# A change to a kernel

A Trainium2 kernel in raw Bass. Each change is traced through the code before it is run; then its result is given, and at the end why.

## The inputs

From the reference program:

~~~python
kernel_name = 'mk_macaron_d1_jaxref_r8_023bc1'
_drawn_inputs = setup_inputs
def setup_inputs(seed: int=0):
    np.random.seed(seed)
    _w = jnp.asarray
    def _L0_attn_setup():
        import jax, jax.numpy as jnp
        import numpy as np
        KEY_DIM = 16
        key = jax.random.key(seed)
        k1, k2, k3, k4, k5 = jax.random.split(key, 5)
        B, N, D, H, KD, VD = (2, 256, 128, 16, 16, 64)
        return {'x': jax.random.normal(k1, (B, N, D), dtype=jnp.float32), 'query_proj': jax.random.normal(k2, (H, KD, D), dtype=jnp.float32) * 0.02, 'key_proj': jax.random.normal(k3, (H, KD, D), dtype=jnp.float32) * 0.02, 'value_proj': jax.random.normal(k4, (H, VD, D), dtype=jnp.float32) * 0.02, 'output_proj': jax.random.normal(k5, (D, H, VD), dtype=jnp.float32) * 0.02}
    _L0_attn_in = _L0_attn_setup()
    def _L0_ffn_setup():
        import jax, jax.numpy as jnp
        import numpy as np
        NS, L, H = (8, 256, 128)
        M, E, K = (512, 8, 2)
        EPS = 1e-09
        key = jax.random.key(seed)
        ks = jax.random.split(key, 5)
        s = 0.02
        return {'x': jax.random.normal(ks[0], (NS, L, H), jnp.float32), 'Wr': jax.random.normal(ks[1], (H, E), jnp.float32) * s, 'br': jnp.zeros((E,), jnp.float32), 'W1': jax.random.normal(ks[2], (E, H, M), jnp.float32) * s, 'b1': jnp.zeros((E, M), jnp.float32), 'W2': jax.random.normal(ks[3], (E, M, H), jnp.float32) * s, 'b2': jnp.zeros((E, H), jnp.float32)}
    _L0_ffn_in = _L0_ffn_setup()
    _d = {'L0_attn_x': _L0_attn_in['x'], 'L0_attn_query_proj': _L0_attn_in['query_proj'], 'L0_attn_key_proj': _L0_attn_in['key_proj'], 'L0_attn_value_proj': _L0_attn_in['value_proj'], 'L0_attn_output_proj': _L0_attn_in['output_proj'], 'L0_ffn_Wr': _L0_ffn_in['Wr'], 'L0_ffn_br': _L0_ffn_in['br'], 'L0_ffn_W1': _L0_ffn_in['W1'], 'L0_ffn_b1': _L0_ffn_in['b1'], 'L0_ffn_W2': _L0_ffn_in['W2'], 'L0_ffn_b2': _L0_ffn_in['b2']}
    _x0 = _d['L0_attn_x']
    _d['L0_attn_x'] = jax.random.normal(jax.random.fold_in(jax.random.key(seed), 1), (2, 1024, 128), dtype=_x0.dtype)
    del _x0
    return _d
def setup_inputs(seed=0):
    import zlib
    import numpy as np
    out = dict(_drawn_inputs(seed))
    spreads = {'L0_ffn_br': (0.0, 0.1), 'L0_ffn_b1': (0.0, 0.469), 'L0_ffn_b2': (0.0, 0.1)}
    factors = {'L0_attn_query_proj': 8.0,
     'L0_attn_key_proj': 8.0,
     'L0_attn_value_proj': 8.0,
     'L0_attn_output_proj': 8.0}
    for name, (base, spread) in spreads.items():
        noise = np.random.default_rng([zlib.crc32(name.encode()), seed]).standard_normal(out[name].shape)
        drawn = base * np.exp(spread * noise) if base else spread * noise
        out[name] = jnp.asarray(drawn.astype(out[name].dtype))
    for name, factor in factors.items():
        out[name] = (out[name] * factor).astype(out[name].dtype)
    return out
~~~

## The kernel

This version passes the check below. Parts that the changes do not touch are left out, as marked.

~~~python
import concourse.bass as bass
from concourse import mybir
from contextlib import ExitStack
F32 = mybir.dt.float32
F32R = mybir.dt.float32r
ALU = mybir.AluOpType
ACT = mybir.ActivationFunctionType
AX = mybir.AxisListType
P = 128
D = 128
B, N = 2, 1024
TOK = B * N
NT = TOK // P
GR = TOK // 512
TPG = NT // GR
E, M = 8, 512
MC = M // P
H, KD, VD = 16, 16, 64
PAIRS = H // 2
QUADS = H // 4
MT = N // P
LN_EPS = 1e-5
EPS = 1e-9
SCALE = float(KD) ** -0.5
PARTS = 4
C_ID, C_TIE = 0, P
C_W = P + E * E
def macaron_kernel(nc, x, cst, wqk, wv, wo, wr, br, w1, b1, w2, b2, out):
    ctx = ExitStack()
    with ctx:
        def sem(name):
            return ctx.enter_context(nc.semaphore(name))
        def sb(name, shape, dt, stack=ctx):
            return stack.enter_context(nc.sbuf_tensor(name, shape, dt))
        ps = ctx.enter_context(nc.psum_tensor("ps", [P, 8 * 512], F32))
        def bank(b, n=1):
            return ps[:, b * 512:(b + n) * 512]
        xt = sb("xt", [P, NT, D], F32)
        xhi = sb("xhi", [P, TOK], F32R)
        xlo = sb("xlo", [P, TOK], F32R)
        xn = sb("xn", [P, 2, TPG, D], F32)
        consts = sb("consts", [P, C_W], F32)
        ident = consts[:, C_ID:C_ID + P]
        tie = consts[:, C_TIE:C_TIE + E * E]
        stats = sb("stats", [P, NT, 6], F32)
        mv = sb("mv", [P, NT, 2], F32)
        rstd = sb("rstd", [P, NT], F32)
# ... lines 48 to 52 left out
        b2_sb = sb("b2_sb", [P, E], F32)
        ffn = ExitStack()
        xf = sb("xf", [P, TOK], F32, ffn)
        acc = sb("acc", [P, TOK], F32, ffn)
        w1raw = sb("w1raw", [P, 2, M], F32, ffn)
        w2raw = sb("w2raw", [P, 2, MC * D], F32, ffn)
        w1hi = sb("w1hi", [P, 2, M], F32R, ffn)
# ... lines 60 to 73 left out
        gT = sb("gT", [P, P], F32, ffn)
        cge = sb("cge", [P, NT, E, E], F32, ffn)
        cgt = sb("cgt", [P, NT, E, E], F32, ffn)
        ffn.close()
        att = ExitStack()
        V = sb("V", [P, NT, H * VD], F32, att)
        early = ExitStack()
        wqkraw = sb("wqkraw", [P, 4 * P], F32, early)
        wqkhi = sb("wqkhi", [P, 4 * P], F32R, early)
        wqklo = sb("wqklo", [P, 4 * P], F32R, early)
        wvraw = sb("wvraw", [P, H * VD], F32, early)
        wvhi = sb("wvhi", [P, H * VD], F32R, early)
        wvlo = sb("wvlo", [P, H * VD], F32R, early)
        sthi = sb("sthi", [P, 4, 512], F32R, early)
        stlo = sb("stlo", [P, 4, 512], F32R, early)
        early.close()
        RING = 4
        ef = sb("ef", [P, RING, N], F32, att)
        ehi = sb("ehi", [P, RING, N], F32R, att)
        elo = sb("elo", [P, RING, N], F32R, att)
        efn = sb("efn", [P, 2, N], F32, att)
        qs = sb("qs", [P, 2, N], F32R, att)
        ks = sb("ks", [P, 2, 2, N], F32R, att)
        vs = sb("vs", [P, RING, 2 * VD], F32R, att)
        vsn = sb("vsn", [P, 2, VD], F32, att)
        oT = sb("oT", [P, 2, N], F32, att)
        wo_sb = sb("wo_sb", [P, 4, D], F32, att)
        nmax = sb("nmax", [P, 8], F32, att)
        esum = sb("esum", [P, 8], F32, att)
        rsum = sb("rsum", [P, 8], F32, att)
        aT = sb("aT", [P, TOK], F32, att)
        att.close()
        qkd = nc.dram_tensor("qk_parts", [2, 2, H, KD, TOK], F32, kind="Internal").ap()
        gd = [nc.dram_tensor(f"gates{f}", [P, P], F32, kind="Internal").ap() for f in range(2)]
        x_v = x.rearrange("b n d -> (b n) d").rearrange("(g t p) d -> g p t d", g=GR, p=P)
        out_v = out.rearrange("b n d -> (b n) d").rearrange("(g t p) d -> g p t d", g=GR, p=P)
        s_x = [sem(f"s_x{g}") for g in range(GR)]
# ... lines 111 to 127 left out
        norms = [Norm(0, None), Norm(1, acc), Norm(2, aT), Norm(3, acc)]
        def back_pe(pe, n, g):
            if g >= 2:
                pe.wait_ge(n.res, g - 1)
            for t in range(TPG):
                at = (g * TPG + t) * P
                last = nc.tensor.transpose(bank(g % 2)[:, t * P:(t + 1) * P], n.src[:, at:at + P], ident)
            last.then_inc(n.back, 1)
        def residual_dve(dve, n, g):
            dve.wait_ge(n.back, g + 1)
            xg = xt[:, g * TPG:(g + 1) * TPG, :]
            nc.vector.tensor_tensor(xg, xg, bank(g % 2).rearrange("p (t d) -> p t d", d=D), ALU.add).then_inc(n.res, 1)
        def norm_pe(pe, n):
            if n.src is not None:
                for g in range(GR):
                    back_pe(pe, n, g)
            for g in range(GR):
                pe.wait_ge(n.xn, g + 1)
                if g >= 2:
                    pe.wait_ge(n.lo, g - 1)
                for t in range(TPG):
                    last = nc.tensor.transpose(bank(6 + g % 2)[:, t * P:(t + 1) * P], xn[:, g % 2, t, :], ident)
                last.then_inc(n.fwd, 1)
        def norm_act(act, n):
            for g in range(GR):
                cols = slice(g * 512, (g + 1) * 512)
                act.wait_ge(n.fwd, g + 1)
                if n.k != 1:
                    nc.scalar.activation(xf[:, cols], bank(6 + g % 2), ACT.Copy).then_inc(n.x32, 1)
                nc.scalar.activation(xhi[:, cols], bank(6 + g % 2), ACT.Copy).then_inc(n.hi, 1)
        def norm_pool(pool, n):
            for g in range(GR):
                r = rstd[:, g * TPG:(g + 1) * TPG]
                pool.wait_ge(n.mv, g + 1)
                nc.gpsimd.tensor_scalar(r, mv[:, g * TPG:(g + 1) * TPG, 1], LN_EPS, None, ALU.add).then_inc(n.eps, 1)
                pool.wait_ge(n.eps, g + 1)
                nc.gpsimd.tensor_tensor(r, r, mhalf[:, :], ALU.pow).then_inc(n.rstd, 1)
        def norm_dve(dve, n):
            def statistics(g):
                if n.src is None:
                    dve.wait_ge(s_x[g], 16)
                else:
                    residual_dve(dve, n, g)
                    dve.wait_ge(n.res, g + 1)
                for t in range(g * TPG, (g + 1) * TPG):
                    last = nc.vector.bn_stats(stats[:, t, :], xt[:, t, :])
                last.then_inc(n.st, 1)
                dve.wait_ge(n.st, g + 1)
                for t in range(g * TPG, (g + 1) * TPG):
                    last = nc.vector.bn_aggr(mv[:, t, :], stats[:, t, :])
                last.then_inc(n.mv, 1)
            def scaled(g):
                dve.wait_ge(n.rstd, g + 1)
                if g >= 2:
                    dve.wait_ge(n.fwd, g - 1)
                for t in range(TPG):
                    a = g * TPG + t
                    last = nc.vector.tensor_scalar(xn[:, g % 2, t, :], xt[:, a, :], mv[:, a, 0:1], rstd[:, a:a + 1],
                                                   ALU.subtract, ALU.mult)
                last.then_inc(n.xn, 1)
            def low(g):
                cols = slice(g * 512, (g + 1) * 512)
                dve.wait_ge(n.hi, g + 1)
                nc.vector.tensor_tensor(xlo[:, cols], bank(6 + g % 2), xhi[:, cols].bitcast(F32),
                                        ALU.subtract).then_inc(n.lo, 1)
            for g in range(GR + 2):
                if g < GR:
                    statistics(g)
                if 0 <= g - 1 < GR:
                    scaled(g - 1)
                if g >= 2:
                    low(g - 2)
        class Ffn:
            def __init__(self, f, n):
                self.f, self.n = f, n
# ... lines 203 to 232 left out
        def load_bias(q, F, e, u):
            q.dma_start(b1_sb[:, u, :], b1[bass.ds(e, 1), :, :].rearrange("a p n -> (a p) n")).then_inc(F.b1[u], 16)
        def ffn_sync(sp, F):
            for e in range(2):
                load_expert(sp, F, e, e)
                load_bias(sp, F, e, e)
            sp.wait_ge(F.gTs, 1)
            sp.dma_start(gd[F.f], gT[:, :]).then_inc(F.gd, 16)
            sp.wait_ge(F.gd, 16)
            for e in range(2):
# ... lines 243 to 252 left out
            def body(i, last):
                for s in range(2 * GR):
                    if not (last and s == 2 * GR - 1):
                        front(i, s + 1)
                    back(i, s)
# ... lines 258 to 300 left out
            def body(i, last):
                for s in range(2 * GR):
                    for mc in range(MC):
                        if not (last and s == 2 * GR - 1):
                            hidden(i, s + 1, mc)
                        output(i, s, mc)
# ... lines 307 to 309 left out
        def ffn_act(act, F):
            act.wait_ge(F.sh, 1)
            nc.scalar.activation(pr[:, :, :], pr[:, :, :], ACT.Exp).then_inc(F.ex, 1)
            def weights(i, u):
                nc.scalar.activation(w1hi[:, u, :], w1raw[:, u, :], ACT.Copy)
                nc.scalar.activation(w2hi[:, u, :], w2raw[:, u, :], ACT.Copy).then_inc(F.whi, 1)
            act.wait_ge(F.w[0], 32)
            weights(0, 0)
            def front(i, s):
                u = s // GR % 2
                if s % GR == 0:
                    act.wait_ge(F.b1[u], i * 16 + (s // (2 * GR) + 1) * 16)
                for mc in range(MC):
                    act.wait_ge(F.h, i * 32 + (4 * s + mc + 1))
                    act.wait_ge(F.lo, i * 32 + (4 * s + mc + 1))
                    nc.scalar.activation(hf[:, mc, :], bank(mc), ACT.Gelu,
                                         bias=b1_sb[:, u, mc:mc + 1]).then_inc(F.gelu, 1)
# ... lines 327 to 334 left out
        def ffn_pool(pool, F):
            nc.gpsimd.memset(acc[:, :], 0.0).then_inc(F.acc0, 1)
            def weights(u):
                nc.gpsimd.tensor_tensor(w1lo[:, u, :], w1raw[:, u, :], w1hi[:, u, :].bitcast(F32), ALU.subtract)
                nc.gpsimd.tensor_tensor(w2lo[:, u, :], w2raw[:, u, :], w2hi[:, u, :].bitcast(F32),
                                        ALU.subtract).then_inc(F.wready, 1)
            pool.wait_ge(F.whi, 1)
            weights(0)
            pool.wait_ge(F.acc0, 1)
            def body(i, last):
                for s in range(2 * GR):
                    tt = s % GR
                    pool.wait_ge(F.scaled, i * 8 + (s + 1 + S0))
                    a = acc[:, tt * 512:(tt + 1) * 512]
                    nc.gpsimd.tensor_tensor(a, a, ysc[:, s % 2, :], ALU.add).then_inc(F.acc, 1)
                    if tt == 0 and next_expert(i, s + 1):
                        pool.wait_ge(F.whi, i * 2 + (s // GR + 2))
                        weights((s // GR + 1) % 2)
# ... lines 353 to 395 left out
            def front(i, s):
                dve.wait_ge(F.y, i * 8 + (s + Y0 - 1))
                for mc in range(MC):
                    dve.wait_ge(F.gelu, i * 32 + (4 * s + mc + 1))
                    nc.vector.tensor_copy(hhi[:, s % 2, mc, :], hf[:, mc, :]).then_inc(F.hi, 1)
                    dve.wait_ge(F.hi, i * 32 + (4 * s + mc + 1))
                    nc.vector.tensor_tensor(hlo[:, s % 2, mc, :], hf[:, mc, :], hhi[:, s % 2, mc, :].bitcast(F32),
                                            ALU.subtract).then_inc(F.lo, 1)
# ... lines 404 to 413 left out
        s_wv = sem("s_wv")
        s_wqk = sem("s_wqk")
        s_whi = sem("s_whi")
        s_wlo = sem("s_wlo")
        s_qk = sem("s_qk")
        s_qkhi = sem("s_qkhi")
        s_qklo = sem("s_qklo")
        s_st = [sem(f"s_st{u}") for u in range(4)]
        s_v = sem("s_v")
        s_va = sem("s_va")
        s_vd = sem("s_vd")
        s_k0 = sem("s_k0")
        s_a0 = sem("s_a0")
        s_pair = [sem(f"s_pair{u}") for u in range(2)]
# ... lines 428 to 432 left out
        s_lo = sem("s_lo")
# ... lines 434 to 437 left out
        s_av = sem("s_av")
# ... lines 439 to 443 left out
        STEPS = 4 * MT
        PST = 2 * MT
        WHOLE = 1
        SPLIT = [0, 2, 3]
        def step(i, b, s):
            return i * STEPS + (b * QUADS * STEPS + s)
        def is_whole(s):
            return s % 4 == WHOLE
# ... lines 452 to 458 left out
        def wait_slot(eng, i, b, s):
            if is_whole(s):
                back = 8
            else:
                back = 6 if s % 4 == 2 else 5
            eng.wait_ge(s_av, step(i, b, s + (AV0 + 1 - back)))
        LEAD = 6
# ... lines 466 to 469 left out
        OUT_SLOT = (LEAD - 2) % 3
        def steps_back(r):
            return {LEAD: 2, LEAD + 1: 2, LEAD + 6: 2, LEAD + 7: 2, LEAD + 8: 5}.get(r, 3)
        def quads(eng, b, body):
            with eng.Fori(0, QUADS - 1) as i:
                body(i, b)
            body(QUADS - 1, b)
        def placed(i, b, s):
            if s >= STEPS and isinstance(i, int) and i == QUADS - 1:
                i, b, s = 0, b + 1, s - STEPS
            return (i, b, s) if b < B else None
        def pair(i, b, p):
            return i * 2 + (b * PAIRS + p)
        def head(i, b, h):
            return i * 4 + (b * H + h)
        UNITS = [(what, hg, g) for g in range(GR) for what in range(2) for hg in range(2)]
        def att_sync(sp):
            sp.wait_ge(norms[1].res, GR)
            sp.dma_start(wqkraw[:, :], wqk).then_inc(s_wqk, 16)
            sp.dma_start(wvraw[:, :], wv).then_inc(s_wv, 16)
            def load_pair(b, j, u):
                cols = slice(b * N, (b + 1) * N)
                for hh in range(2):
                    for c in range(PARTS):
                        rows = slice(hh * 64 + c * KD, hh * 64 + (c + 1) * KD)
                        for what, dst, part in ((0, qs[rows, u, :], c // 2), (1, ks[rows, u, hh, :], c % 2)):
                            src = qkd[what, part, bass.ds(j * 2 + hh, 1), :, cols]
                            sp.dma_start(dst.bitcast(F32), src.rearrange("a k n -> (a k) n")).then_inc(s_pair[u], 16)
            def load_wo(h, u):
                for part in range(2):
                    sp.dma_start(wo_sb[part * VD:(part + 1) * VD, u, :],
                                 wo[bass.ds(h, 1), :, :].rearrange("a v d -> (a v) d")).then_inc(s_wo[u], 16)
            for n, (what, hg, g) in enumerate(UNITS):
                sp.wait_ge(s_qklo, n + 1)
                rows = slice(hg * 8, hg * 8 + 8)
                for part, st in enumerate((sthi, stlo)):
                    dst = qkd[what, part, rows, :, g * 512:(g + 1) * 512].rearrange("h k n -> (h k) n")
                    sp.dma_start(dst, st[:, n % 4, :].bitcast(F32)).then_inc(s_st[n % 4], 16)
            for u in range(4):
                sp.wait_ge(s_st[u], 32 * len(UNITS) // 4)
            sp.wait_ge(s_k0, 1)
            for p in range(2):
                load_pair(0, p, p)
            for h in range(4):
                load_wo(h, h)
            def body(i, b):
                wrapped = isinstance(i, int)
                if wrapped and b == B - 1:
                    return
                for u in range(2):
                    sp.wait_ge(s_s, step(i, b, (u + 1) * PST))
                    if wrapped:
                        load_pair(b + 1, u, u)
                    else:
                        load_pair(b, i * 2 + (u + 2), u)
                    for h in (2 * u, 2 * u + 1):
                        sp.wait_ge(s_op, head(i, b, h + 1 + OP0))
                        load_wo(h if wrapped else i * 4 + (h + 4), h)
            for b in range(B):
                quads(sp, b, body)
        def att_pe(pe):
            pe.wait_ge(s_wlo, 1)
            for n, (what, hg, g) in enumerate(UNITS):
                if what == 0 and hg == 0:
                    pe.wait_ge(norms[1].lo, g + 1)
                if n >= 4:
                    pe.wait_ge(s_qklo, n - 3)
                cols = slice(g * 512, (g + 1) * 512)
                w = slice((what * 2 + hg) * P, (what * 2 + hg + 1) * P)
                nc.tensor.matmul(bank(n % 4), wqklo[:, w], xhi[:, cols], start=True, stop=False)
                nc.tensor.matmul(bank(n % 4), wqkhi[:, w], xlo[:, cols], start=False, stop=False)
                nc.tensor.matmul(bank(n % 4), wqkhi[:, w], xhi[:, cols], start=False, stop=True).then_inc(s_qk, 1)
            pe.wait_ge(s_wlo, 2)
            for unit in range(2 * NT):
                t, half = divmod(unit, 2)
                if unit >= 4:
                    pe.wait_ge((s_va, s_vd)[unit % 2], (unit - 4) // 2 + 1)
                w = slice(half * 512, (half + 1) * 512)
                cols = slice(t * P, (t + 1) * P)
                o = bank(4 + unit % 4)
                nc.tensor.matmul(o, xlo[:, cols], wvhi[:, w], start=True, stop=False)
                nc.tensor.matmul(o, xhi[:, cols], wvlo[:, w], start=False, stop=False)
                nc.tensor.matmul(o, xhi[:, cols], wvhi[:, w], start=False, stop=True).then_inc(s_v, 1)
            pe.wait_ge(s_va, NT)
            pe.wait_ge(s_vd, NT)
            def scores(i, b, s):
                if placed(i, b, s) is None:
                    return
# ... lines 558 to 605 left out
            def body(i, b):
                for s in range(STEPS):
                    r = s % PST
                    if r != 0:
                        scores(i, b, s + LEAD)
                    if r == PST - 1:
                        ahead = LEAD - 2
                        while placed(i, b, s + ahead) is None or ring_slot(s + ahead) != OUT_SLOT:
                            ahead -= 1
                        pe.wait_ge(s_exp, step(i, b, s + ahead + (1 + EXP0)))
                        outproj(i, b, s // MT - 1)
                    products(i, b, s)
                    if r == PST - 1:
                        scores(i, b, s + LEAD + 1)
                        outproj(i, b, s // MT)
            for b in range(B):
                quads(pe, b, body)
        def att_act(act):
            act.wait_ge(s_wqk, 16)
            nc.scalar.activation(wqkhi[:, :], wqkraw[:, :], ACT.Copy).then_inc(s_whi, 1)
            act.wait_ge(s_wv, 16)
            nc.scalar.activation(wvhi[:, :], wvraw[:, :], ACT.Copy).then_inc(s_whi, 1)
            for n, (what, hg, g) in enumerate(UNITS):
                act.wait_ge(s_qk, n + 1)
                if n >= 4:
                    act.wait_ge(s_st[n % 4], 32 * (n // 4))
                nc.scalar.activation(sthi[:, n % 4, :], bank(n % 4), ACT.Copy,
                                     scale=(SCALE, 1.0)[what]).then_inc(s_qkhi, 1)
            for unit in range(0, 2 * NT, 2):
                act.wait_ge(s_v, unit + 1)
                nc.scalar.activation(V[:, unit // 2, 0:512], bank(4 + unit % 4), ACT.Copy).then_inc(s_va, 1)
            nc.scalar.activation(mark[:, 12:13], ident[:, 0:1], ACT.Copy).then_inc(s_exp, EXP0)
            def exps(i, b, s):
                at = placed(i, b, s)
                if at:
                    i1, b1, s1 = at
                    c = s1 % 8
                    act.wait_ge(s_max, step(i1, b1, s1 + 1))
                    if is_whole(s1):
                        wait_slot(act, i1, b1, s1)
                        e = efn[:, s1 // 4 % 2, :]
                    else:
                        act.wait_ge(s_lo, nth(i1, b1, s1) + 1)
                        e = ef[:, slot_of(s1), :]
                    nc.scalar.activation(e, bank(2 * ring_slot(s1), 2), ACT.Exp, bias=nmax[:, c:c + 1],
                                         accum_out=esum[:, c:c + 1]).then_inc(s_exp, 1)
                if s > 0 and not is_whole(s - 1):
                    i1, b1, s1 = placed(i, b, s - 1)
                    act.wait_ge(s_exp, step(i1, b1, s1 + (1 + EXP0)))
                    wait_slot(act, i1, b1, s1)
                    n = slot_of(s1)
                    nc.scalar.activation(ehi[:, n, :], ef[:, n, :], ACT.Copy).then_inc(s_hi, 1)
            exps(0, 0, 0)
            def body(i, b):
                for s in range(STEPS):
                    exps(i, b, s + 1)
            for b in range(B):
                quads(act, b, body)
        def att_dve(dve):
            for n, (what, hg, g) in enumerate(UNITS):
                dve.wait_ge(s_qkhi, n + 1)
                nc.vector.scalar_tensor_tensor(stlo[:, n % 4, :], bank(n % 4), (SCALE, 1.0)[what],
                                               sthi[:, n % 4, :].bitcast(F32), ALU.mult,
                                               ALU.subtract).then_inc(s_qklo, 1)
            for unit in range(1, 2 * NT, 2):
                dve.wait_ge(s_v, unit + 1)
                nc.vector.tensor_copy(V[:, unit // 2, 512:1024], bank(4 + unit % 4)).then_inc(s_vd, 1)
            nc.vector.memset(mark[:, 8:9], 0.0).then_inc(s_av, AV0)
            nc.vector.memset(mark[:, 9:10], 0.0).then_inc(s_lo, LO0)
            nc.vector.memset(mark[:, 10:11], 0.0).then_inc(s_op, OP0)
            nc.vector.memset(mark[:, 11:12], 0.0).then_inc(s_o, O0)
            nc.vector.memset(mark[:, 13:14], 0.0).then_inc(s_sum, SUM0)
            dve.wait_ge(s_va, NT)
            def front(i, b, s):
                at = placed(i, b, s)
                if at:
                    i1, b1, s1 = at
                    dve.wait_ge(s_s, step(i1, b1, s1 + 1))
                    nc.vector.tensor_reduce(nmax[:, s1 % 8:s1 % 8 + 1], bank(2 * ring_slot(s1), 2), AX.X, ALU.max,
                                            negate=True).then_inc(s_max, 1)
                def values(i, b, s):
                    return V[:, b * MT + s % MT, bass.ds(i * (4 * VD) + s // MT * VD, VD)]
                one = placed(i, b, s - 1) if s >= 1 else None
                two = placed(i, b, s - 2) if s >= 2 else None
                if one:
                    i1, b1, s1 = one
                    c = s1 % 8
                    dve.wait_ge(s_exp, step(i1, b1, s1 + (1 + EXP0)))
                    nc.vector.reciprocal(rsum[:, c:c + 1], esum[:, c:c + 1]).then_inc(s_rs, 1)
                if two and not is_whole(two[2]):
                    i2, b2, s2 = two
                    c, n = s2 % 8, slot_of(s2)
                    dve.wait_ge(s_vsh, nth(i2, b2, s2) + 1)
                    nc.vector.scalar_tensor_tensor(vs[:, n, VD:2 * VD], values(i2, b2, s2), rsum[:, c:c + 1],
                                                   vs[:, n, 0:VD].bitcast(F32), ALU.mult,
                                                   ALU.subtract).then_inc(s_vsl, 1)
                if one:
                    c = s1 % 8
                    wait_slot(dve, i1, b1, s1)
                    dve.wait_ge(s_rs, step(i1, b1, s1 + 1))
                    if is_whole(s1):
                        dst, done = vsn[:, s1 // 4 % 2, :], s_vsn
                    else:
                        dst, done = vs[:, slot_of(s1), 0:VD], s_vsh
                    nc.vector.tensor_scalar(dst, values(i1, b1, s1), rsum[:, c:c + 1], None,
                                            ALU.mult).then_inc(done, 1)
            AHEAD = 6
            for s in range(AHEAD + 1):
                front(0, 0, s)
            def body(i, b):
                for s in range(STEPS):
                    if s % PST != 0:
                        front(i, b, s + AHEAD)
                    h = s // MT
                    if s % MT == MT - 1:
                        dve.wait_ge(s_op, head(i, b, h + (OP0 - 1)))
                        for half in range(2):
                            if half == 0:
                                dve.wait_ge(s_avh, head(i, b, h + 1))
                            else:
                                dve.wait_ge(s_av, step(i, b, s + (1 + AV0)))
                            nc.vector.tensor_copy(oT[:, h % 2, half * 512:(half + 1) * 512],
                                                  bank(6 + half)).then_inc(s_o, 1)
                    if s % PST == PST - 1:
                        front(i, b, s + AHEAD + 1)
                        dve.wait_ge(s_op, head(i, b, h + (1 + OP0)))
                        dve.wait_ge(s_sum, pair(i, b, s // PST) + SUM0)
                        a = aT[:, b * N:(b + 1) * N]
                        nc.vector.tensor_tensor(a, a, bank(2 * OUT_SLOT, 2), ALU.add).then_inc(s_sum, 1)
            dve.wait_ge(s_a0, 1)
            for b in range(B):
                quads(dve, b, body)
        def att_pool(pool):
            pool.wait_ge(s_whi, 1)
            nc.gpsimd.tensor_tensor(wqklo[:, :], wqkraw[:, :], wqkhi[:, :].bitcast(F32), ALU.subtract).then_inc(s_wlo, 1)
            pool.wait_ge(s_whi, 2)
            nc.gpsimd.tensor_tensor(wvlo[:, :], wvraw[:, :], wvhi[:, :].bitcast(F32), ALU.subtract).then_inc(s_wlo, 1)
            nc.gpsimd.memset(ks[:, :, :, :].bitcast(F32), 0.0).then_inc(s_k0, 1)
            nc.gpsimd.memset(aT[:, :], 0.0).then_inc(s_a0, 1)
            def body(i, b):
                for s in range(STEPS):
                    if not is_whole(s):
                        n = slot_of(s)
                        pool.wait_ge(s_hi, nth(i, b, s) + 1)
                        wait_slot(pool, i, b, s)
                        nc.gpsimd.tensor_tensor(elo[:, n, :], ef[:, n, :], ehi[:, n, :].bitcast(F32),
                                                ALU.subtract).then_inc(s_lo, 1)
# ... lines 753 to 788 left out
        def _(act):
            act.wait_ge(s_cst, 64)
            norm_act(act, norms[0])
            ffn_act(act, ffns[0])
            norm_act(act, norms[1])
            att_act(act)
            norm_act(act, norms[2])
            ffn_act(act, ffns[1])
        @block.vector
        def _(dve):
            dve.wait_ge(s_cst, 64)
            norm_dve(dve, norms[0])
            ffn_dve(dve, ffns[0])
            norm_dve(dve, norms[1])
            att_dve(dve)
            norm_dve(dve, norms[2])
            ffn_dve(dve, ffns[1])
# ... lines 806 to 808 left out
        def _(pe):
            pe.wait_ge(s_cst, 64)
            norm_pe(pe, norms[0])
            ffn_pe(pe, ffns[0])
            pe.wait_ge(ffns[0].acc, A0 + GR * E)
            norm_pe(pe, norms[1])
            att_pe(pe)
            pe.wait_ge(s_sum, B * PAIRS + SUM0)
            norm_pe(pe, norms[2])
            ffn_pe(pe, ffns[1])
            pe.wait_ge(ffns[1].acc, A0 + GR * E)
            for g in range(GR):
                back_pe(pe, norms[3], g)
def kernel(L0_attn_x, L0_attn_query_proj, L0_attn_key_proj, L0_attn_value_proj, L0_attn_output_proj,
# ... lines 823 to 846 left out
    for name, a in arrays.items():
        a = np.ascontiguousarray(a)
        feed[f"in_{name}"] = a
        args.append(nc.dram_tensor(f"in_{name}", a.shape, F32, kind="ExternalInput").ap())
    args.append(nc.dram_tensor("out_0", (B, N, D), F32, kind="ExternalOutput").ap())
# ... lines 852 to 854 left out
~~~

## The check

Each version is built for the chip and then run in the instruction-level simulator with its race detector on. The run must end, and the outputs must be finite and agree with the reference within bounds. A version can fail by a data race, a semaphore race, a deadlock, NaN or inf, wrong values, a read of memory that it has not written, or a refusal by the build. The simulator fills memory that was never written with NaN and refuses most reads of bytes that still belong to an earlier tile.

## Change 1, to the kernel above

~~~diff
--- before.py
+++ after.py
@@ -36,6 +36,9 @@
         def bank(b, n=1):
             return ps[:, b * 512:(b + n) * 512]
         xt = sb("xt", [P, NT, D], F32)
+        pairs_values = ExitStack()
+        vq = sb("vq", [P, 2, MT, 2 * VD], F32, pairs_values)
+        pairs_values.close()
         xhi = sb("xhi", [P, TOK], F32R)
         xlo = sb("xlo", [P, TOK], F32R)
         xn = sb("xn", [P, 2, TPG, D], F32)
@@ -53,7 +56,6 @@
         b2_sb = sb("b2_sb", [P, E], F32)
         ffn = ExitStack()
         xf = sb("xf", [P, TOK], F32, ffn)
-        acc = sb("acc", [P, TOK], F32, ffn)
         w1raw = sb("w1raw", [P, 2, M], F32, ffn)
         w2raw = sb("w2raw", [P, 2, MC * D], F32, ffn)
         w1hi = sb("w1hi", [P, 2, M], F32R, ffn)
@@ -74,9 +76,23 @@
         gT = sb("gT", [P, P], F32, ffn)
         cge = sb("cge", [P, NT, E, E], F32, ffn)
         cgt = sb("cgt", [P, NT, E, E], F32, ffn)
+        acc = sb("acc", [P, TOK], F32, ffn)
         ffn.close()
+        RING = 4
         att = ExitStack()
         V = sb("V", [P, NT, H * VD], F32, att)
+        qs = sb("qs", [P, 2, N], F32R, att)
+        oT = sb("oT", [P, 2, N], F32, att)
+        wo_sb = sb("wo_sb", [P, 4, D], F32, att)
+        nmax = sb("nmax", [P, 8], F32, att)
+        esum = sb("esum", [P, 8], F32, att)
+        rsum = sb("rsum", [P, 8], F32, att)
+        aT = sb("aT", [P, TOK], F32, att)
+        vs = sb("vs", [P, RING, 2 * VD], F32R, att)
+        vsn = sb("vsn", [P, 2, VD], F32, att)
+        efn = sb("efn", [P, 2, N], F32, att)
+        ef = sb("ef", [P, RING, N], F32, att)
+        ks = sb("ks", [P, 2, 2, N], F32R, att)
         early = ExitStack()
         wqkraw = sb("wqkraw", [P, 4 * P], F32, early)
         wqkhi = sb("wqkhi", [P, 4 * P], F32R, early)
@@ -87,21 +103,8 @@
         sthi = sb("sthi", [P, 4, 512], F32R, early)
         stlo = sb("stlo", [P, 4, 512], F32R, early)
         early.close()
-        RING = 4
-        ef = sb("ef", [P, RING, N], F32, att)
         ehi = sb("ehi", [P, RING, N], F32R, att)
         elo = sb("elo", [P, RING, N], F32R, att)
-        efn = sb("efn", [P, 2, N], F32, att)
-        qs = sb("qs", [P, 2, N], F32R, att)
-        ks = sb("ks", [P, 2, 2, N], F32R, att)
-        vs = sb("vs", [P, RING, 2 * VD], F32R, att)
-        vsn = sb("vsn", [P, 2, VD], F32, att)
-        oT = sb("oT", [P, 2, N], F32, att)
-        wo_sb = sb("wo_sb", [P, 4, D], F32, att)
-        nmax = sb("nmax", [P, 8], F32, att)
-        esum = sb("esum", [P, 8], F32, att)
-        rsum = sb("rsum", [P, 8], F32, att)
-        aT = sb("aT", [P, TOK], F32, att)
         att.close()
         qkd = nc.dram_tensor("qk_parts", [2, 2, H, KD, TOK], F32, kind="Internal").ap()
         gd = [nc.dram_tensor(f"gates{f}", [P, P], F32, kind="Internal").ap() for f in range(2)]
@@ -137,24 +140,28 @@
             dve.wait_ge(n.back, g + 1)
             xg = xt[:, g * TPG:(g + 1) * TPG, :]
             nc.vector.tensor_tensor(xg, xg, bank(g % 2).rearrange("p (t d) -> p t d", d=D), ALU.add).then_inc(n.res, 1)
+        def forward_pe(pe, n, g):
+            pe.wait_ge(n.xn, g + 1)
+            if g >= 2:
+                pe.wait_ge(n.lo, g - 1)
+            for t in range(TPG):
+                last = nc.tensor.transpose(bank(6 + g % 2)[:, t * P:(t + 1) * P], xn[:, g % 2, t, :], ident)
+            last.then_inc(n.fwd, 1)
         def norm_pe(pe, n):
             if n.src is not None:
                 for g in range(GR):
                     back_pe(pe, n, g)
             for g in range(GR):
-                pe.wait_ge(n.xn, g + 1)
-                if g >= 2:
-                    pe.wait_ge(n.lo, g - 1)
-                for t in range(TPG):
-                    last = nc.tensor.transpose(bank(6 + g % 2)[:, t * P:(t + 1) * P], xn[:, g % 2, t, :], ident)
-                last.then_inc(n.fwd, 1)
+                forward_pe(pe, n, g)
+        def high_act(act, n, g):
+            cols = slice(g * 512, (g + 1) * 512)
+            act.wait_ge(n.fwd, g + 1)
+            if n.k != 1:
+                nc.scalar.activation(xf[:, cols], bank(6 + g % 2), ACT.Copy).then_inc(n.x32, 1)
+            nc.scalar.activation(xhi[:, cols], bank(6 + g % 2), ACT.Copy).then_inc(n.hi, 1)
         def norm_act(act, n):
             for g in range(GR):
-                cols = slice(g * 512, (g + 1) * 512)
-                act.wait_ge(n.fwd, g + 1)
-                if n.k != 1:
-                    nc.scalar.activation(xf[:, cols], bank(6 + g % 2), ACT.Copy).then_inc(n.x32, 1)
-                nc.scalar.activation(xhi[:, cols], bank(6 + g % 2), ACT.Copy).then_inc(n.hi, 1)
+                high_act(act, n, g)
         def norm_pool(pool, n):
             for g in range(GR):
                 r = rstd[:, g * TPG:(g + 1) * TPG]
@@ -162,41 +169,41 @@
                 nc.gpsimd.tensor_scalar(r, mv[:, g * TPG:(g + 1) * TPG, 1], LN_EPS, None, ALU.add).then_inc(n.eps, 1)
                 pool.wait_ge(n.eps, g + 1)
                 nc.gpsimd.tensor_tensor(r, r, mhalf[:, :], ALU.pow).then_inc(n.rstd, 1)
+        def statistics_dve(dve, n, g):
+            if n.src is None:
+                dve.wait_ge(s_x[g], 16)
+            else:
+                residual_dve(dve, n, g)
+                dve.wait_ge(n.res, g + 1)
+            for t in range(g * TPG, (g + 1) * TPG):
+                last = nc.vector.bn_stats(stats[:, t, :], xt[:, t, :])
+            last.then_inc(n.st, 1)
+            dve.wait_ge(n.st, g + 1)
+            for t in range(g * TPG, (g + 1) * TPG):
+                last = nc.vector.bn_aggr(mv[:, t, :], stats[:, t, :])
+            last.then_inc(n.mv, 1)
+        def scaled_dve(dve, n, g):
+            dve.wait_ge(n.rstd, g + 1)
+            if g >= 2:
+                dve.wait_ge(n.fwd, g - 1)
+            for t in range(TPG):
+                a = g * TPG + t
+                last = nc.vector.tensor_scalar(xn[:, g % 2, t, :], xt[:, a, :], mv[:, a, 0:1], rstd[:, a:a + 1],
+                                               ALU.subtract, ALU.mult)
+            last.then_inc(n.xn, 1)
+        def low_dve(dve, n, g):
+            cols = slice(g * 512, (g + 1) * 512)
+            dve.wait_ge(n.hi, g + 1)
+            nc.vector.tensor_tensor(xlo[:, cols], bank(6 + g % 2), xhi[:, cols].bitcast(F32),
+                                    ALU.subtract).then_inc(n.lo, 1)
         def norm_dve(dve, n):
-            def statistics(g):
-                if n.src is None:
-                    dve.wait_ge(s_x[g], 16)
-                else:
-                    residual_dve(dve, n, g)
-                    dve.wait_ge(n.res, g + 1)
-                for t in range(g * TPG, (g + 1) * TPG):
-                    last = nc.vector.bn_stats(stats[:, t, :], xt[:, t, :])
-                last.then_inc(n.st, 1)
-                dve.wait_ge(n.st, g + 1)
-                for t in range(g * TPG, (g + 1) * TPG):
-                    last = nc.vector.bn_aggr(mv[:, t, :], stats[:, t, :])
-                last.then_inc(n.mv, 1)
-            def scaled(g):
-                dve.wait_ge(n.rstd, g + 1)
-                if g >= 2:
-                    dve.wait_ge(n.fwd, g - 1)
-                for t in range(TPG):
-                    a = g * TPG + t
-                    last = nc.vector.tensor_scalar(xn[:, g % 2, t, :], xt[:, a, :], mv[:, a, 0:1], rstd[:, a:a + 1],
-                                                   ALU.subtract, ALU.mult)
-                last.then_inc(n.xn, 1)
-            def low(g):
-                cols = slice(g * 512, (g + 1) * 512)
-                dve.wait_ge(n.hi, g + 1)
-                nc.vector.tensor_tensor(xlo[:, cols], bank(6 + g % 2), xhi[:, cols].bitcast(F32),
-                                        ALU.subtract).then_inc(n.lo, 1)
             for g in range(GR + 2):
                 if g < GR:
-                    statistics(g)
+                    statistics_dve(dve, n, g)
                 if 0 <= g - 1 < GR:
-                    scaled(g - 1)
+                    scaled_dve(dve, n, g - 1)
                 if g >= 2:
-                    low(g - 2)
+                    low_dve(dve, n, g - 2)
         class Ffn:
             def __init__(self, f, n):
                 self.f, self.n = f, n
@@ -236,6 +243,8 @@
             for e in range(2):
                 load_expert(sp, F, e, e)
                 load_bias(sp, F, e, e)
+            if F.f == 0:
+                att_weights_sync(sp)
             sp.wait_ge(F.gTs, 1)
             sp.dma_start(gd[F.f], gT[:, :]).then_inc(F.gd, 16)
             sp.wait_ge(F.gd, 16)
@@ -315,6 +324,8 @@
                 nc.scalar.activation(w2hi[:, u, :], w2raw[:, u, :], ACT.Copy).then_inc(F.whi, 1)
             act.wait_ge(F.w[0], 32)
             weights(0, 0)
+            if F.f == 0:
+                att_weights_act(act)
             def front(i, s):
                 u = s // GR % 2
                 if s % GR == 0:
@@ -340,6 +351,8 @@
                                         ALU.subtract).then_inc(F.wready, 1)
             pool.wait_ge(F.whi, 1)
             weights(0)
+            if F.f == 0:
+                att_weights_pool(pool)
             pool.wait_ge(F.acc0, 1)
             def body(i, last):
                 for s in range(2 * GR):
@@ -421,7 +434,7 @@
         s_st = [sem(f"s_st{u}") for u in range(4)]
         s_v = sem("s_v")
         s_va = sem("s_va")
-        s_vd = sem("s_vd")
+        s_vq = [sem(f"s_vq{u}") for u in range(2)]
         s_k0 = sem("s_k0")
         s_a0 = sem("s_a0")
         s_pair = [sem(f"s_pair{u}") for u in range(2)]
@@ -483,10 +496,8 @@
         def head(i, b, h):
             return i * 4 + (b * H + h)
         UNITS = [(what, hg, g) for g in range(GR) for what in range(2) for hg in range(2)]
+        V_PER = 2 * NT // len(UNITS)
         def att_sync(sp):
-            sp.wait_ge(norms[1].res, GR)
-            sp.dma_start(wqkraw[:, :], wqk).then_inc(s_wqk, 16)
-            sp.dma_start(wvraw[:, :], wv).then_inc(s_wv, 16)
             def load_pair(b, j, u):
                 cols = slice(b * N, (b + 1) * N)
                 for hh in range(2):
@@ -499,19 +510,33 @@
                 for part in range(2):
                     sp.dma_start(wo_sb[part * VD:(part + 1) * VD, u, :],
                                  wo[bass.ds(h, 1), :, :].rearrange("a v d -> (a v) d")).then_inc(s_wo[u], 16)
-            for n, (what, hg, g) in enumerate(UNITS):
+            def load_values(b, j, u):
+                src = V[:, b * MT:(b + 1) * MT, bass.ds(j * (2 * VD), 2 * VD)]
+                sp.dma_start(vq[:, u, :, :], src).then_inc(s_vq[u], 16)
+            def stage(n):
+                what, hg, g = UNITS[n]
                 sp.wait_ge(s_qklo, n + 1)
                 rows = slice(hg * 8, hg * 8 + 8)
                 for part, st in enumerate((sthi, stlo)):
                     dst = qkd[what, part, rows, :, g * 512:(g + 1) * 512].rearrange("h k n -> (h k) n")
                     sp.dma_start(dst, st[:, n % 4, :].bitcast(F32)).then_inc(s_st[n % 4], 16)
+            half = len(UNITS) // B
+            for n in range(half):
+                stage(n)
+            for u in range(4):
+                sp.wait_ge(s_st[u], 32 * half // 4)
+            sp.wait_ge(s_k0, 1)
+            load_pair(0, 0, 0)
+            for n in range(half, len(UNITS)):
+                stage(n)
+            load_pair(0, 1, 1)
+            for h in range(4):
+                load_wo(h, h)
+            sp.wait_ge(s_va, 2 * NT)
+            for p in range(2):
+                load_values(0, p, p)
             for u in range(4):
                 sp.wait_ge(s_st[u], 32 * len(UNITS) // 4)
-            sp.wait_ge(s_k0, 1)
-            for p in range(2):
-                load_pair(0, p, p)
-            for h in range(4):
-                load_wo(h, h)
             def body(i, b):
                 wrapped = isinstance(i, int)
                 if wrapped and b == B - 1:
@@ -525,33 +550,45 @@
                     for h in (2 * u, 2 * u + 1):
                         sp.wait_ge(s_op, head(i, b, h + 1 + OP0))
                         load_wo(h if wrapped else i * 4 + (h + 4), h)
+                    if wrapped:
+                        load_values(b + 1, u, u)
+                    else:
+                        load_values(b, i * 2 + (u + 2), u)
             for b in range(B):
                 quads(sp, b, body)
         def att_pe(pe):
-            pe.wait_ge(s_wlo, 1)
-            for n, (what, hg, g) in enumerate(UNITS):
+            n = norms[1]
+            for g in range(3):
+                back_pe(pe, n, g)
+            forward_pe(pe, n, 0)
+            back_pe(pe, n, 3)
+            forward_pe(pe, n, 1)
+            pe.wait_ge(s_wlo, 2)
+            for u, (what, hg, g) in enumerate(UNITS):
                 if what == 0 and hg == 0:
-                    pe.wait_ge(norms[1].lo, g + 1)
-                if n >= 4:
-                    pe.wait_ge(s_qklo, n - 3)
+                    pe.wait_ge(n.lo, g + 1)
+                if u >= 2:
+                    pe.wait_ge(s_qklo, u - 1)
                 cols = slice(g * 512, (g + 1) * 512)
                 w = slice((what * 2 + hg) * P, (what * 2 + hg + 1) * P)
-                nc.tensor.matmul(bank(n % 4), wqklo[:, w], xhi[:, cols], start=True, stop=False)
-                nc.tensor.matmul(bank(n % 4), wqkhi[:, w], xlo[:, cols], start=False, stop=False)
-                nc.tensor.matmul(bank(n % 4), wqkhi[:, w], xhi[:, cols], start=False, stop=True).then_inc(s_qk, 1)
-            pe.wait_ge(s_wlo, 2)
-            for unit in range(2 * NT):
-                t, half = divmod(unit, 2)
-                if unit >= 4:
-                    pe.wait_ge((s_va, s_vd)[unit % 2], (unit - 4) // 2 + 1)
-                w = slice(half * 512, (half + 1) * 512)
-                cols = slice(t * P, (t + 1) * P)
-                o = bank(4 + unit % 4)
-                nc.tensor.matmul(o, xlo[:, cols], wvhi[:, w], start=True, stop=False)
-                nc.tensor.matmul(o, xhi[:, cols], wvlo[:, w], start=False, stop=False)
-                nc.tensor.matmul(o, xhi[:, cols], wvhi[:, w], start=False, stop=True).then_inc(s_v, 1)
-            pe.wait_ge(s_va, NT)
-            pe.wait_ge(s_vd, NT)
+                o = bank(2 + u % 2)
+                nc.tensor.matmul(o, wqklo[:, w], xhi[:, cols], start=True, stop=False)
+                nc.tensor.matmul(o, wqkhi[:, w], xlo[:, cols], start=False, stop=False)
+                nc.tensor.matmul(o, wqkhi[:, w], xhi[:, cols], start=False, stop=True).then_inc(s_qk, 1)
+                for unit in range(u * V_PER, (u + 1) * V_PER):
+                    t, half = divmod(unit, 2)
+                    if unit >= 2:
+                        pe.wait_ge(s_va, unit - 1)
+                    w = slice(half * 512, (half + 1) * 512)
+                    cols = slice(t * P, (t + 1) * P)
+                    o = bank(4 + unit % 2)
+                    nc.tensor.matmul(o, xlo[:, cols], wvhi[:, w], start=True, stop=False)
+                    nc.tensor.matmul(o, xhi[:, cols], wvlo[:, w], start=False, stop=False)
+                    nc.tensor.matmul(o, xhi[:, cols], wvhi[:, w], start=False, stop=True).then_inc(s_v, 1)
+                if u % 4 == 1 and g < 2:
+                    forward_pe(pe, n, g + 2)
+            pe.wait_ge(s_va, 2 * NT)
+            pe.wait_ge(s_qklo, len(UNITS))
             def scores(i, b, s):
                 if placed(i, b, s) is None:
                     return
@@ -620,20 +657,36 @@
                         outproj(i, b, s // MT)
             for b in range(B):
                 quads(pe, b, body)
-        def att_act(act):
+        def att_weights_sync(sp):
+            sp.dma_start(wqkraw[:, :], wqk).then_inc(s_wqk, 16)
+            sp.dma_start(wvraw[:, :], wv).then_inc(s_wv, 16)
+        def att_weights_act(act):
             act.wait_ge(s_wqk, 16)
             nc.scalar.activation(wqkhi[:, :], wqkraw[:, :], ACT.Copy).then_inc(s_whi, 1)
             act.wait_ge(s_wv, 16)
             nc.scalar.activation(wvhi[:, :], wvraw[:, :], ACT.Copy).then_inc(s_whi, 1)
+        def att_weights_pool(pool):
+            pool.wait_ge(s_whi, 1)
+            nc.gpsimd.tensor_tensor(wqklo[:, :], wqkraw[:, :], wqkhi[:, :].bitcast(F32), ALU.subtract).then_inc(s_wlo, 1)
+            pool.wait_ge(s_whi, 2)
+            nc.gpsimd.tensor_tensor(wvlo[:, :], wvraw[:, :], wvhi[:, :].bitcast(F32), ALU.subtract).then_inc(s_wlo, 1)
+            nc.gpsimd.memset(ks[:, :, :, :].bitcast(F32), 0.0).then_inc(s_k0, 1)
+        def att_act(act):
+            for g in range(2):
+                high_act(act, norms[1], g)
             for n, (what, hg, g) in enumerate(UNITS):
                 act.wait_ge(s_qk, n + 1)
                 if n >= 4:
                     act.wait_ge(s_st[n % 4], 32 * (n // 4))
-                nc.scalar.activation(sthi[:, n % 4, :], bank(n % 4), ACT.Copy,
+                nc.scalar.activation(sthi[:, n % 4, :], bank(2 + n % 2), ACT.Copy,
                                      scale=(SCALE, 1.0)[what]).then_inc(s_qkhi, 1)
-            for unit in range(0, 2 * NT, 2):
-                act.wait_ge(s_v, unit + 1)
-                nc.scalar.activation(V[:, unit // 2, 0:512], bank(4 + unit % 4), ACT.Copy).then_inc(s_va, 1)
+                for unit in range(n * V_PER, (n + 1) * V_PER):
+                    t, half = divmod(unit, 2)
+                    act.wait_ge(s_v, unit + 1)
+                    nc.scalar.activation(V[:, t, half * 512:(half + 1) * 512], bank(4 + unit % 2),
+                                         ACT.Copy).then_inc(s_va, 1)
+                if n % 4 == 1 and g < 2:
+                    high_act(act, norms[1], g + 2)
             nc.scalar.activation(mark[:, 12:13], ident[:, 0:1], ACT.Copy).then_inc(s_exp, EXP0)
             def exps(i, b, s):
                 at = placed(i, b, s)
@@ -662,20 +715,30 @@
             for b in range(B):
                 quads(act, b, body)
         def att_dve(dve):
-            for n, (what, hg, g) in enumerate(UNITS):
-                dve.wait_ge(s_qkhi, n + 1)
-                nc.vector.scalar_tensor_tensor(stlo[:, n % 4, :], bank(n % 4), (SCALE, 1.0)[what],
-                                               sthi[:, n % 4, :].bitcast(F32), ALU.mult,
+            n = norms[1]
+            statistics_dve(dve, n, 0)
+            statistics_dve(dve, n, 1)
+            scaled_dve(dve, n, 0)
+            statistics_dve(dve, n, 2)
+            scaled_dve(dve, n, 1)
+            low_dve(dve, n, 0)
+            statistics_dve(dve, n, 3)
+            low_dve(dve, n, 1)
+            scaled_dve(dve, n, 2)
+            for u, (what, hg, g) in enumerate(UNITS):
+                dve.wait_ge(s_qkhi, u + 1)
+                nc.vector.scalar_tensor_tensor(stlo[:, u % 4, :], bank(2 + u % 2), (SCALE, 1.0)[what],
+                                               sthi[:, u % 4, :].bitcast(F32), ALU.mult,
                                                ALU.subtract).then_inc(s_qklo, 1)
-            for unit in range(1, 2 * NT, 2):
-                dve.wait_ge(s_v, unit + 1)
-                nc.vector.tensor_copy(V[:, unit // 2, 512:1024], bank(4 + unit % 4)).then_inc(s_vd, 1)
+                if u == 1:
+                    scaled_dve(dve, n, 3)
+                if u % 4 == 2 and g < 2:
+                    low_dve(dve, n, g + 2)
             nc.vector.memset(mark[:, 8:9], 0.0).then_inc(s_av, AV0)
             nc.vector.memset(mark[:, 9:10], 0.0).then_inc(s_lo, LO0)
             nc.vector.memset(mark[:, 10:11], 0.0).then_inc(s_op, OP0)
             nc.vector.memset(mark[:, 11:12], 0.0).then_inc(s_o, O0)
             nc.vector.memset(mark[:, 13:14], 0.0).then_inc(s_sum, SUM0)
-            dve.wait_ge(s_va, NT)
             def front(i, b, s):
                 at = placed(i, b, s)
                 if at:
@@ -684,7 +747,8 @@
                     nc.vector.tensor_reduce(nmax[:, s1 % 8:s1 % 8 + 1], bank(2 * ring_slot(s1), 2), AX.X, ALU.max,
                                             negate=True).then_inc(s_max, 1)
                 def values(i, b, s):
-                    return V[:, b * MT + s % MT, bass.ds(i * (4 * VD) + s // MT * VD, VD)]
+                    h = s // MT
+                    return vq[:, h // 2 % 2, s % MT, h % 2 * VD:(h % 2 + 1) * VD]
                 one = placed(i, b, s - 1) if s >= 1 else None
                 two = placed(i, b, s - 2) if s >= 2 else None
                 if one:
@@ -703,6 +767,9 @@
                     c = s1 % 8
                     wait_slot(dve, i1, b1, s1)
                     dve.wait_ge(s_rs, step(i1, b1, s1 + 1))
+                    if s1 % PST == 0:
+                        p1 = s1 // PST
+                        dve.wait_ge(s_vq[p1 % 2], i1 * 16 + (b1 * QUADS + p1 // 2 + 1) * 16)
                     if is_whole(s1):
                         dst, done = vsn[:, s1 // 4 % 2, :], s_vsn
                     else:
@@ -736,11 +803,6 @@
             for b in range(B):
                 quads(dve, b, body)
         def att_pool(pool):
-            pool.wait_ge(s_whi, 1)
-            nc.gpsimd.tensor_tensor(wqklo[:, :], wqkraw[:, :], wqkhi[:, :].bitcast(F32), ALU.subtract).then_inc(s_wlo, 1)
-            pool.wait_ge(s_whi, 2)
-            nc.gpsimd.tensor_tensor(wvlo[:, :], wvraw[:, :], wvhi[:, :].bitcast(F32), ALU.subtract).then_inc(s_wlo, 1)
-            nc.gpsimd.memset(ks[:, :, :, :].bitcast(F32), 0.0).then_inc(s_k0, 1)
             nc.gpsimd.memset(aT[:, :], 0.0).then_inc(s_a0, 1)
             def body(i, b):
                 for s in range(STEPS):
@@ -790,7 +852,6 @@
             act.wait_ge(s_cst, 64)
             norm_act(act, norms[0])
             ffn_act(act, ffns[0])
-            norm_act(act, norms[1])
             att_act(act)
             norm_act(act, norms[2])
             ffn_act(act, ffns[1])
@@ -799,7 +860,6 @@
             dve.wait_ge(s_cst, 64)
             norm_dve(dve, norms[0])
             ffn_dve(dve, ffns[0])
-            norm_dve(dve, norms[1])
             att_dve(dve)
             norm_dve(dve, norms[2])
             ffn_dve(dve, ffns[1])
@@ -811,7 +871,6 @@
             norm_pe(pe, norms[0])
             ffn_pe(pe, ffns[0])
             pe.wait_ge(ffns[0].acc, A0 + GR * E)
-            norm_pe(pe, norms[1])
             att_pe(pe)
             pe.wait_ge(s_sum, B * PAIRS + SUM0)
             norm_pe(pe, norms[2])
~~~

### Trace

1. Hunks in order.
 - `vq` (8 KiB per partition) is allocated and closed before `xhi`, so it aliases `xhi`.
 - `acc` moves to the end of the `ffn` stack.
 - In `att`, `qs`, `oT`, `wo_sb`, the small tiles, `aT`, `vs`, `vsn`, `efn`, `ef` and `ks` move before `early`. Only `ehi` and `elo` now follow `early.close()`.
 - The norm functions are split into per-group pieces.
 - The attention weight load, split and `ks` memset move into FFN 0 on sync, act and pool.
 - `s_vd` goes and `s_vq[2]` comes; `s_va` now counts to 32.
 - `att_sync` becomes `stage` halves, an early `load_pair(0, 0, 0)` and `load_values`.
 - `att_pe`, `att_act` and `att_dve` interleave norm 1, QK (banks 2, 3) and V (banks 4, 5).
 - `values` reads `vq`.
 - The `norm_*` calls for `norms[1]` go from pe, act and dve.

2. Space. Att before `early`: V 64, qs 8, oT 8, wo_sb 2, aT 8, vs 2, vsn 0.5, efn 8, ef 16, ks 16, about 132.6 KiB. `early` adds 2+2+2+4+4+4+8+8 = 34 KiB, giving 166.6. The fixed tiles are about 30 KiB, so the sum is near 197 against about 208 usable. Growth over the earlier 164.6 is 2 KiB. It fits.

3. Do the prefetched weights land on live FFN tiles? `ks` starts at 116.6 KiB of the shared region, `early` at 132.6. The FFN total is partly left out (lines 60 to 73), so it cannot be formed; nothing printed shows an overlap. Left open.

4. Norm 1 interleave, is there a cycle? PE: back 0, 1, 2 (res 1), fwd 0 (xn 1), back 3 (res 2), fwd 1 (xn 2). DVE: stat 0, 1, scaled 0, stat 2, scaled 1, low 0 (hi 1, from fwd 1), stat 3 (back 4), low 1, scaled 2. Each needs only earlier items. At u=1 PE runs fwd 2 (xn 3, lo 1), ACT high 2, DVE scaled 3 (fwd 2); DVE low 2 at u=2 needs hi 3. At u=5 fwd 3 needs xn 4 and lo 2; low 3 comes at u=6; u=12 needs lo 4. No cycle.

5. PSUM banks. QK unit u reuses bank 2+u%2 after `pe.wait_ge(s_qklo, u - 1)`, so unit u-2 has been read by both ACT and DVE, and DVE itself waits `s_qkhi`. V unit reuse waits `s_va, unit - 1`. Back uses 0 and 1, forward 6 and 7. V unit t = u lies in group g = u//4, whose `lo` was awaited. Before scores, `s_va` 32 and `s_qklo` 16 are awaited. Closed.

6. `vq` over `xhi`: `load_values` follows `sp.wait_ge(s_va, 2 * NT)`, so all V matmuls have finished, and the QK matmuls precede them on PE, where matmuls complete in program order. Norm 2 rewrites `xhi` long after the last product. Closed.

7. `s_vq` counts. Pair 0: 16, one load. At loop i, s1=32 gives p1=2 and the wait is (i+2)*16 for b=0; the loads to slot 0 are the initial one plus i+1. At b=1, s1=0 needs (4+1)*16 = 80, and the loads are 1+3+1 = 5. Middle and last agree. Reload of slot u follows `s_op` of both its heads, whose products needed `vs` built from `vq`. DVE reaches the pair 2 wait in body step 27, after pair 0's out-projection at step 15, so there is no deadlock.

8. `ehi` and `elo` over `early`. From the start of `early`, in KiB: wqk tiles 0 to 6, wvraw 6 to 10, wvhi 10 to 14, wvlo 14 to 18, sthi 18 to 26, stlo 26 to 34. `ehi` is 0 to 16 and `elo` 16 to 32, with 4 KiB slots. `ehi` covers only weights, whose PE readers finish before scores via `s_va`. `elo` slot 0 (16 to 20) covers sthi[0] (18 to 20); slot 1 covers sthi[1] and sthi[2]; slot 2 sthi[3] and stlo[0]; slot 3 stlo[1] and stlo[2]. Whatever `slot_of` returns (left out), every slot hits a staging tile.

9. What orders the last staging DMAs, units 12 to 15, before the first `elo` write? They read `sthi`/`stlo` and raise `s_st[0..3]` from 96 to 128. ACT's largest wait is `32 * (n // 4)` = 96 at n=12 to 15, which covers units up to 11. Previously it came before every `load_pair`, so scores could not start without it.

10. The chain to the first `elo` write: pool waits `s_hi` for step 0 and `wait_slot`, which for the first ring round is met by the AV0 mark. `ehi` of step 0 is issued in `exps(0, 0, 1)` after the exps of steps 0 and 1, which need `s_max` 1 and 2. These come from DVE `front` 0 and 1, which need `s_s`. PE scores need `s_va` 32, `s_qklo` 16 and pair 0's data, whose DMAs were issued after unit 7 only. `s_qklo` 16 is what permits the unit 15 DMA to be issued; it does not report that it has finished. `scores` is left out and unchanged, and before this change it had no reason to wait on `s_st`.

11. Could another SP transfer imply it? DVE waits `s_vq[0]` in `front(0, 0, 1)`, but after that front's `tensor_reduce`, so `s_max` 2 and thus `elo` of step 0 do not depend on it. Even where it is awaited, the Trainium skill's DMA page says completion is not FIFO per issuing engine. `load_pair(0, 1, 1)` serves later steps. So the GpSimd write of `elo` and the DMA reads of `sthi`/`stlo` for units 12 to 15 are unordered, a write after read hazard.

12. Remaining: `load_pair(0, ...)` reads qkd columns of b=0, written by units 0 to 7, and waits `32 * half // 4` = 64; correct. Body loads for b=1 follow the 128 wait. `aT` memset comes after the FFN on pool. No use of `s_vd` remains in the printed lines.

13. Weighing: counts, banks and `vq` hold. The fault is the moved `s_st` wait together with `elo` now lying over the staging tiles. An unordered pair exists on every schedule, so a race detector should report it before any value is compared. The open point of step 3 ranks lower. The forecast is a data race.

Verdict before the run: it fails with a data race (chance of passing: 13 in 100).

### Result

The version failed with a data race.

~~~text
RaceCondition: Single-core race (core 0)
WRITE(elo) without proper synchronization with prior op READ(sthi) that updates s_st0 to 112, but this WRITE only waited on s_st0 >= 96. The prior op is SDMA packets on HWDGE queue of SP (qSPDynamicHW) engines 0,1,2,3,4,5,6,7,8,9,10,11,12,13,14,15 (#83 on engine 0).
Prior Instruction I-188 :  SP DMACopy wait:S[s_qklo]>=13 out=[dt.float32@qk_parts_set+1536:[[2048, 128], [1, 512]]] in=[dt.float32@sthi_set:[[2048, 128], [1, 512]]] queue=qSPDynamicHW mode=Copy oob_is_err=True cce_op=AluOpType.bypass single_packet=False ant_dge_precooked=True  update:S[s_st0]+=16
Current Instruction I-873 :  PL TensorTensor wait:S[s_av]>=R[Pool_tmp_870] out=[dt.float32r@elo_set:[[4096, 128], [1, 1024]]] in=[dt.float32@ef_set:[[4096, 128], [1, 1024]], dt.float32@ehi_set:[[4096, 128], [1, 1024]]] op=AluOpType.subtract  update:S[s_lo]++1
~~~

## Trying a fix

Steps 8 to 11 found it. I-188, waiting for `s_qklo` 13, is unit 12's `sthi` read, which takes `s_st0` to 112; I-873, Pool's `elo` write, inherits only ACT's 96. Pool needs 128 on all four `s_st` semaphores, which covers the `stlo` reads as well.

~~~diff
--- before.py
+++ after.py
@@ -805,4 +805,6 @@
         def att_pool(pool):
             nc.gpsimd.memset(aT[:, :], 0.0).then_inc(s_a0, 1)
+            for u in range(4):
+                pool.wait_ge(s_st[u], 32 * len(UNITS) // 4)
             def body(i, b):
                 for s in range(STEPS):
~~~

Each slot serves four units of two DMAs, so 4 * 32 = 128 is its final count and every staging read ends before Pool's first `elo` write. SP issues those DMAs without needing anything Pool does after the `aT` memset, so no cycle arises, and no later increment can race. The early SP loads stay. What remains is a hidden fault, chiefly in left-out FFN tiles or the `vq` reuse; a pass is more likely. Chance of passing: 80 in 100.

The patched version passed the check.

The run confirms that waiting for 128 on all four `s_st` semaphores in `att_pool` removes the race and that no further fault shows in this check; the patched version was not run on a chip. The patch cures the fault. It gives up a little overlap: the first `elo` write, into slot 0, waits for all staging transfers, though it covers only `sthi[0]` among the staging tiles. The try's "Pool needs 128 on all four" says more than the message shows: the reported pair concerns `s_st[0]` alone, and a wait on that semaphore alone was not run. The early pair load stays.

## Why change 1 failed

The deciding rule is from the Trainium skill's page "DMA: Bandwidth & Descriptors": only the full count shows that a transfer is done. Pool's first `elo` write inherits 96 on `s_st[0]`, which does not cover unit 12. In the passing kernel SP's full wait preceded every `load_pair`, so scores likely could not start early (`scores` is left out). On a chip nothing else printed orders the pair, so the staged query part could be corrupted; how often is not run.

The trace in hindsight. The forecast was right. Steps 8 to 10 decided it, and they hold. The 34 KiB of `early`, the slot map, 64, 96 and 128 for `s_st`, and 80 for `s_vq` all recount.

Step 9's "scores could not start without it" and step 10's "pair 0's data" rest on `scores`, which is left out; `wait_slot` "met by the AV0 mark" holds whatever AV0 is, because step 0 waits for only AV0 - 4.

Step 11 is right that the `elo` write of step 0 does not depend on `s_vq[0]`, but its "Even where it is awaited" is wrong for these reads. Within one ring a later packet's write comes after an earlier packet's read. The staging reads and `load_values` both have 128 partitions as their slowest dimension and so use the same 16 rings of SP's queue. A full `s_vq[0]` therefore shows that the staging reads issued before it are over. The `elo` writes of steps 2 and later follow DVE's wait on it, through `s_max` and `s_hi`, so step 11's unordered set of units 12 to 15 is too wide. What is left is step 0's write over unit 12's `sthi` read, the pair in the message.

Step 13's "`elo` now lying over the staging tiles" is misleading. In the passing kernel `elo` began 32 KiB after the start of `early` and already lay over `stlo[3]`, and `ehi`, at 16 to 32, lay over the rest of the staging tiles. The overlap was there before; the change moved it and took away the wait that came first.

Step 2's fixed total rests partly on left-out lines. The doubt of step 3 about live FFN tiles is settled for this check only: the patched version keeps the same layout and passes.

To carry over. When a change moves a tile over DMA staging buffers or moves a wait on their completion semaphore, check that the first write to each staged byte still follows the last transfer that reads it. The full final count, here 128, shows that; the last ring-reuse wait does not. A full count of a later DMA shows it too, for earlier reads on the rings which that DMA itself uses.
